# A change to a kernel

A Trainium2 kernel in raw Bass. Each change is traced through the code before it is run; then its result is given, and at the end why.

## The inputs

From the reference program:

~~~python
kernel_name = 'mk_gnn_preln_d4_gnn_r8_73d48a'
~~~

The reference program's inputs, by name, type and shape:

~~~text
x: float32 [6250, 64]
src: int32 [200000]
dst: int32 [200000]
edge_attr_64: float32 [200000, 64]
edge_weight: float32 [200000]
L0_gnn_W1: float32 [64, 64]
L0_gnn_b1: float32 [64]
L0_gnn_W2: float32 [64, 64]
L0_gnn_b2: float32 [64]
L0_gnn_G1: float32 [64, 64]
L0_gnn_g1: float32 [64]
L0_gnn_G2: float32 [64, 64]
L0_gnn_g2: float32 [64]
L1_gnn_W: float32 [64, 64]
L1_gnn_b: float32 [64]
L2_gnn_W: float32 [64, 64]
L2_gnn_b: float32 [64]
L3_gnn_Wl0: float32 [64, 64]
L3_gnn_bl0: float32 [64]
L3_gnn_Wr0: float32 [64, 64]
L3_gnn_Wl1: float32 [64, 64]
L3_gnn_bl1: float32 [64]
L3_gnn_Wr1: float32 [64, 64]
~~~

## The kernel

This version passes the check below. Parts that the changes do not touch are left out, as marked.

~~~python
import concourse.bass as bass
from concourse import mybir
from contextlib import ExitStack
P = 128
N_NODES, N_EDGES, D = 6250, 200000, 64
NW = -(-N_NODES // P)
NWP = NW + NW % 2
NODES = NW * P
DUMMY = NODES - 1
CH = 512
R = 8
EDGES = -(-N_EDGES // (R * P)) * R * P
TILES = EDGES // P
CHUNKS = EDGES // CH
QT = CH // P
CSTEPS = CHUNKS + NW - 1
# ... lines 17 to 22 stand in the diff
EPS = 1e-5
def ds(start, size):
    return bass.DynSlice(start, size)
def wait(eng, sem, value):
    if not isinstance(value, int) or value > 0:
        eng.wait_ge(sem, value)
def gnn_kernel(nc, x, edge_t, dst_tiles, src_tiles, src_rows, dst_rows, w_rows, w1g1, w2g2, b1g1, b2g2,
               w_gcn, w_l2, w_l0, w_r0, w_l1, w_r1, b_gcn, b_l2, b_l0, b_l1, out):
    f32, bf16, i32 = mybir.dt.float32, mybir.dt.bfloat16, mybir.dt.int32
    ALU, ACT, AX = mybir.AluOpType, mybir.ActivationFunctionType, mybir.AxisListType
    ctx = ExitStack()
    with ctx:
        def sb(name, shape, dt=f32):
            return ctx.enter_context(nc.sbuf_tensor(name, shape, dt))
        def sem(name):
# ... lines 38 to 48 stand in the diff
        scale1 = sb("scale1", [P, NWP])
        scale2 = sb("scale2", [P, NWP])
        scale3 = sb("scale3", [P, NWP])
        mean = sb("mean", [P, NWP])
        rstd = sb("rstd", [P, NWP])
        iota = sb("iota", [P, TSTEPS])
        dkey_c = sb("dkey_c", [P, CSTEPS * QT])
        dkey = sb("dkey", [P, TSTEPS])
# ... lines 57 to 67 stand in the diff
        drow_i = s1v[:, TILES:2 * TILES].bitcast(i32)
        wrow = s2v[:, 0:TILES]
        mask = s2v[:, TILES:2 * TILES]
        run = skey[:, 0:TILES]
        pos = accv[:, 0:TILES]
# ... lines 73 to 75 left out
        ident = sb("ident", [P, P])
        before = sb("before", [P, P])
        ones = sb("ones", [P, P])
        wcol = sb("wcol", [P, NW])
        wfirst = sb("wfirst", [P, NW])
        pidx = sb("pidx", [P, 1])
# ... lines 82 to 91 stand in the diff
        w2s = sb("w2s", [P, P])
        b1s = sb("b1s", [P, 1])
        b2s = H[:, 0:CH // D, :].rearrange("p a b -> p (a b)")
        b2t = H[:, CH // D:2 * CH // D, :].rearrange("p a b -> p (a b)")
        b2u = H[:, 2 * CH // D:3 * CH // D, :].rearrange("p a b -> p (a b)")
        b2b = sb("b2b", [P, CH], bf16)
        onesb = sb("onesb", [P, P], bf16)
# ... lines 99 to 119 stand in the diff
        s_v = sem("s_v")
        s_cnt, s_tot, s_wst, s_wind, s_wsum, s_win = (sem(n) for n in ("s_cnt", "s_tot", "s_wst", "s_wind", "s_wsum", "s_win"))
        s_slot, s_stg, s_sc = sem("s_slot"), sem("s_stg"), [sem(f"s_sc{i}") for i in range(2)]
        s_xc = [sem(f"s_xc{i}") for i in range(R0)]
        s_mm1, s_h1, s_mm2, s_sl, s_msg, s_oh0, s_scat, s_acc = (sem(n) for n in (
            "s_mm1", "s_h1", "s_mm2", "s_sl", "s_msg", "s_oh0", "s_scat", "s_acc"))
        s_dp, s_do, s_dm = sem("s_dp"), sem("s_do"), sem("s_dm")
        s_rec = sem("s_rec")
        s_idx, s_g = ([sem(f"{n}{i}") for i in range(2)] for n in ("s_idx", "s_g"))
# ... lines 129 to 134 stand in the diff
        s_tab, s_tst, s_fin, s_out = sem("s_tab"), sem("s_tst"), sem("s_fin"), sem("s_out")
        block = ctx.enter_context(nc.Block())
        N_WEIGHTS = 4 + 6 + 4
        PASSES = 4
        GROUPS = [list(range(g, min(g + 4, NWP // 2))) for g in range(0, NWP // 2, 4)]
        LINEARS = [1, 1, 2, 2]
        def load(eng, ap, top):
            _, values = nc.values_load_multi_w_load_instructions(
                ap, engines=[eng.engine], min_val=0, max_val=top,
                skip_runtime_bounds_check_because="counts of windows that have begun, the first of which always has, and steps at which they begin")
            return values
        def windows(eng, tab, s, n):
            return load(eng, tab[0:1, ds(s, n)], NW - 1)
        def less(a, b, top):
            return nc.s_assert_within(a - b, 0, top, skip_runtime_bounds_check_because="each step goes to a window or to a tile, and window w begins w steps or more after the first")
        @block.sync
        def _(sp):
# ... lines 152 to 163 left out
            def chunk(s, u, w):
                c = less(s, w, CHUNKS - 1)
                wait(sp, s_mm1, s - R0 + 1)
                sp.dma_start(xs[:, u, :], edge_t[ds(c, 1), :, :].rearrange("a p e -> (a p) e")).then_inc(s_xc[u], 16)
            for s, w in enumerate(windows(sp, dwin_c, 0, R0)):
                chunk(s, s, w)
            with sp.Fori(1, CSTEPS // R0, 1) as i:
                for u, w in enumerate(windows(sp, dwin_c, i * R0, R0)):
                    chunk(i * R0 + u, u, w)
            for p in range(2):
# ... lines 174 to 183 stand in the diff
                    sp.dma_start(idx_s[:, p, :], rows[:, ds((i * 2 + p) * R, R)]).then_inc(s_idx[p], 16)
                for p in range(2):
                    stage(0, p)
# ... lines 187 to 192 stand in the diff
            sp.dma_start(out[full * P:N_NODES, :], X[0:N_NODES - full * P, full, :]).then_inc(s_out, 16)
            sp.wait_ge(s_out, 32)
        @block.gpsimd
        def _(pool):
# ... lines 197 to 227 left out
            def gather(k, i, p):
                pool.wait_ge(s_idx[p], (i + (k * (TURNS // 2) + 1)) * 16)
                pool.sem_inc(s_begun, 1)
# ... lines 231 to 237 stand in the diff
                with pool.Fori(1, TURNS // 2, 1) as i:
                    for p in range(2):
                        gather(k, i, p)
        @block.scalar
        def _(act):
# ... lines 243 to 268 left out
            def linear(k):
                for g, pairs in enumerate(GROUPS):
                    for o in range(LINEARS[k]):
                        at_n[0] += 1
# ... lines 273 to 296 stand in the diff
                    if k < 2:
                        act.wait_ge(s_var, 3 + 2 * k)
                        sc = scale1 if k == 0 else scale2
# ... lines 300 to 312 stand in the diff
        def _(pe):
            pe.wait_ge(s_const, 6)
# ... lines 315 to 323 stand in the diff
                for j in range(0, steps, 512):
                    m = min(512, steps - j)
                    last = nc.tensor.matmul(ps[0:1, 4 + j // 512, 0:m], ones[0:NW, 0:1], s2v[0:NW, TILES + j:TILES + j + m],
                                            start=True, stop=True)
                last.then_inc(s_wsum, 1)
# ... lines 329 to 331 left out
            def up(s, u):
                wait(pe, s_h1, s - 1)
                pe.wait_ge(s_xc[u], 16 * (s // R0 + 1) if isinstance(s, int) else (s - u) * (16 // R0) + 16)
                for h in range(2):
                    last = nc.tensor.matmul(ps[:, 2 * (u % 2) + h, 0:CH // 2], w1s[:, h, :],
# ... lines 337 to 369 left out
            def degree(i, p, first, last):
                pe.wait_ge(s_do, i * 2 + (p + 1))
                for u in range(R):
                    ins = nc.tensor.matmul(ps[:, 7, 0:NW], ohd[:, u, :], ohw[:, u, :], start=first and u == 0,
                                           stop=last and u == R - 1, skip_group_check=True)
                ins.then_inc(s_dm, 1)
            at_n, ev_n = [0], [0]
            def linear(k):
# ... lines 378 to 389 left out
                for g in range(len(GROUPS)):
# ... lines 391 to 396 left out
                    for j in range(len(GROUPS[g])):
                        for o in range(n_op):
                            last = nc.tensor.matmul(ps[:, 4 + g % 2, j * P:(j + 1) * P], at[:, g % 2, o, j * P:(j + 1) * P],
                                                    wns[ws[o]][:, :], start=o == 0, stop=o == n_op - 1)
                    last.then_inc(s_y, 1)
                ev_n[0] += len(GROUPS)
            def add_up(k, i, p):
                pe.wait_ge(s_oh, i * 2 + (k * TURNS + p + 1))
                pe.wait_ge(s_g[p], i * (16 * R) + 16 * R * (k * (TURNS // 2) + 1))
                for u in range(R):
# ... lines 407 to 429 stand in the diff
            def link(ins):
                chain[0] += 1
                ins.then_inc(s_v, 1)
                dve.wait_ge(s_v, chain[0])
# ... lines 434 to 474 left out
            V.scalar_tensor_tensor(out=slot_i[:, :], in0=slot_i[:, :], scalar=float(TILES), in1=srow_i,
                                   op0=ALU.mult, op1=ALU.add).then_inc(s_slot, 1)
            dve.wait_ge(s_slot, 1)
            link(V.tensor_single_scalar(tmp_i, drow_i, 7, op=ALU.logical_shift_right))
# ... lines 479 to 484 stand in the diff
                link(V.tensor_copy(wst[:, 0:1], wst_i[:, 1:2]))
                link(V.tensor_scalar(wst[:, 1:2], wst[:, 0:1], float(last), pidx[0:NW, :], ALU.min, ALU.add))
                steps = CSTEPS if n == 0 else TSTEPS
# ... lines 488 to 494 stand in the diff
                    ins = V.tensor_single_scalar(tab[:, j:j + m], ps[0:1, 4 + j // 512, 0:m], -1.0, op=ALU.add)
                ins.then_inc(s_win, 1)
                dve.wait_ge(s_win, n + 1)
            def relay(w, n, q, steps, key):
                s = load(dve, wbeg[n][0:1, ds(w, 1)], steps // q - 1)[0]
                t = less(s, w, TILES // q - 1)
                to, of = s1v[:, ds(s * q, TILES)], s2v[:, ds(t * q, TILES)]
                if key:
                    ins = V.tensor_scalar(to, of, wfirst[:, ds(w, 1)], None, ALU.add)
                else:
                    ins = V.tensor_copy(to, of)
                ins.then_inc(s_lay2, 1)
# ... lines 507 to 595 left out
            def degree(i, p):
                t = i * 2 + p
                wait(dve, s_dm, t)
                wide = lambda v, n: v.rearrange("p (r a) -> p r a", a=1).broadcast_to([P, R, n])
                V.tensor_tensor(ohd, iota_q.broadcast_to([P, R, P]), wide(lo_f[:, ds(t * R, R)], P), ALU.is_equal)
                V.tensor_tensor(ohw[:, :, :], wcol[:, :].rearrange("p (a n) -> p a n", a=1).broadcast_to([P, R, NW]),
                                wide(hi_f[:, ds(t * R, R)], NW), ALU.is_equal).then_inc(s_dp, 1)
                dve.wait_ge(s_dp, t + 1)
                V.tensor_tensor(ohw[:, :, :], ohw[:, :, :], wide(wgt[:, ds(t * R, R)], NW), ALU.mult).then_inc(s_do, 1)
# ... lines 605 to 622 left out
            def degrees(sc, deg):
# ... lines 624 to 627 left out
                V.tensor_scalar(sc[:, :], sc[:, :], 1.0, None, ALU.add).then_inc(s_var, 1)
                var_n[0] += 1
                dve.wait_ge(s_std, var_n[0])
# ... lines 631 to 636 stand in the diff
                def onehot(i, p):
                    t = i * 2 + p
                    wait(dve, s_mm, k * TURNS + i * 2 + p - 1)
                    wide = lambda v: v.rearrange("p (r a) -> p r a", a=1).broadcast_to([P, R, P])
                    ins = V.tensor_tensor(oh[:, p, :, :], iota_q.broadcast_to([P, R, P]), wide(key[:, ds(t * R, R)]),
                                          ALU.is_equal)
                    if k == 1:
                        ins.then_inc(s_wt, 1)
                        dve.wait_ge(s_wt, t + 1)
                        ins = V.tensor_tensor(oh[:, p, :, :], oh[:, p, :, :], wide(swgt[:, ds(t * R, R)]), ALU.mult)
                    ins.then_inc(s_oh, 1)
                def add(i, p):
                    t = i * 2 + p
                    turn = i * 2 + (k * TURNS + p + 1)
                    if not isinstance(i, int):
                        turn = dve.snap(turn)
                    w = windows(dve, tab, t * R, R)
                    dve.wait_ge(s_mm, turn)
                    for u in range(R):
                        wait(dve, s_add[u - 1], turn if u else turn - 1)
                        to = ACC[:, ds(w[u], 1), 0:D].rearrange("p a b -> p (a b)")
                        V.tensor_tensor(to, to, ps[:, 2 * p + u // 4, D * (u % 4):D * (u % 4 + 1)], ALU.add).then_inc(s_add[u], 1)
# ... lines 659 to 680 stand in the diff
            degrees(scale1, scale3[:, :])
            V.memset(scale3[:, 0:1], 0.0).then_inc(s_op, 1)
# ... lines 683 to 690 stand in the diff
                                        op0=ALU.max, op1=ALU.add))
            layernorm()
            dve.wait_ge(s_dm, DEGREE_TURNS)
# ... lines 694 to 697 left out
            V.tensor_copy(ACC[:, :, 0:D], S1[:, :, :]).then_inc(s_tab, 1)
            spread(1)
            V.tensor_tensor(S1[:, :, :], ACC[:, :, 0:D], bc(scale2), ALU.mult).then_inc(s_op, 1)
            dve.wait_ge(s_op, 2)
            link(V.tensor_tensor(X[:, :, :], X[:, :, :], bias(bns[1], NWP), ALU.add))
            products(lambda ww, nw, y: V.tensor_tensor(X[:, ww, :], X[:, ww, :], y, ALU.add))
# ... lines 704 to 719 stand in the diff
def kernel(**inputs):
    import numpy as np
# ... lines 722 to 768 left out
~~~

## The check

Each version is built for the chip and then run in the instruction-level simulator with its race detector on. The run must end, and the outputs must be finite and agree with the reference within bounds. A version can fail by a data race, a semaphore race, a deadlock, NaN or inf, wrong values, a read of memory that it has not written, or a refusal by the build. The simulator fills memory that was never written with NaN and refuses most reads of bytes that still belong to an earlier tile.

## Change 1, to the kernel above

~~~diff
--- before.py
+++ after.py
@@ -17,6 +17,15 @@
 TSTEPS = TILES + NW - 1
 R0 = 4
 TURNS = TSTEPS // R
+BLOCKS = NW * NW
+BSTEPS = TILES + BLOCKS - 1
+G = 4
+UNITS = BSTEPS // G
+UNITS0 = TILES // R // 2 * 4
+ROWS = BSTEPS // P
+SPAN = 512
+TCH = -(-TILES // P)
+OVER = 65536 // NW + 1
 DEGREE_TURNS = TILES // R
 WIDE = 3328
 MW = D + 1
@@ -38,11 +47,13 @@
             return ctx.enter_context(nc.semaphore(name))
         records = nc.dram_tensor("records", (EDGES, 4), i32).ap()
         table = nc.dram_tensor("table", (NODES, D), f32).ap()
+        dense = nc.dram_tensor("dense", ((NW + 2) * P * NW, P), f32).ap()
+        places = nc.dram_tensor("places", (1, BSTEPS), i32).ap()
         X = sb("X", [P, NWP, D])
         H = sb("H", [P, NWP, D])
         ACC = sb("ACC", [P, NWP, MW])
-        s1v = sb("S1", [P, WIDE])
-        s2v = sb("S2", [P, WIDE])
+        s12 = sb("s12", [P, 2 * WIDE])
+        s1v, s2v = s12[:, 0:WIDE], s12[:, WIDE:2 * WIDE]
         S1 = s1v[:, 0:NWP * D].rearrange("p (a b) -> p a b", b=D)
         S2 = s2v[:, 0:NWP * D].rearrange("p (a b) -> p a b", b=D)
         count = sb("count", [P, NWP])
@@ -57,11 +68,12 @@
         dget = sb("dget", [P, TSTEPS], i32)
         rec = sb("rec", [P, TILES, 4], i32)
         recf = rec[:, :, :].bitcast(f32)
-        skey = sb("skey", [P, TSTEPS])
-        sget = sb("sget", [P, TSTEPS], i32)
-        swgt = sb("swgt", [P, TSTEPS])
-        hi_f = sb("hi_f", [P, TILES])
-        lo_f = sb("lo_f", [P, TILES])
+        laid = sb("laid", [P, 3 * TSTEPS])
+        skey = laid[:, 0:TSTEPS]
+        sget = laid[:, TSTEPS:2 * TSTEPS].bitcast(i32)
+        swgt = laid[:, 2 * TSTEPS:3 * TSTEPS]
+        hilo = sb("hilo", [P, 2 * TILES])
+        hi_f, lo_f = hilo[:, 0:TILES], hilo[:, TILES:2 * TILES]
         slot_i = sb("slot_i", [P, TILES], i32)
         accv = ACC[:, :, :].rearrange("p a b -> p (a b)")
         srow_i = s1v[:, 0:TILES].bitcast(i32)
@@ -82,10 +94,14 @@
         cnt = sb("cnt", [P, 2, NW])
         cex = sb("cex", [P, 2, NW])
         base = sb("base", [P, NW])
+        mark = sb("mark", [32, P])
+        block_at = sb("block_at", [32, P])
+        parts = sb("parts", [P, ROWS // 4 * 4 + TCH])
         wst_i = sb("wst_i", [NW, 4], i32)
         wst = sb("wst", [NW, 4])
-        wbeg = [sb(f"wbeg{i}", [1, NW], i32) for i in range(3)]
+        wbeg = [sb(f"wbeg{i}", [1, NW], i32) for i in range(2)]
         dwin_c = sb("dwin_c", [1, CSTEPS], i32)
+        place_s = dwin_c[:, 0:6 * G]
         dwin_t = sb("dwin_t", [1, TSTEPS], i32)
         swin_t = sb("swin_t", [1, TSTEPS], i32)
         w1s = sb("w1s", [P, 2, P])
@@ -99,21 +115,39 @@
         part = sb("part", [P, 3])
         wns = [sb(f"wn{i}", [P, P]) for i in range(6)]
         bns = [sb(f"bn{i}", [P, D]) for i in range(4)]
-        ring = sb("ring", [P, R0 * CH])
+        ring = sb("ring", [P, (UNITS - UNITS0) * G])
         xs = ring[:, 0:2 * CH].rearrange("p (r e) -> p r e", r=R0)
         h1 = ring[:, 2 * CH:4 * CH].rearrange("p (r e) -> p r e", r=2)
-        at = ring[:, :].rearrange("p (a b e) -> p a b e", a=2, b=2)
+        at = ring[:, 0:4 * CH].rearrange("p (a b e) -> p a b e", a=2, b=2)
         mlp = sb("mlp", [P, 2 * QT * (2 * D + MW)])
         quarters = lambda at, n: mlp[:, at * 2 * QT:(at + n) * 2 * QT].rearrange("p (a q d) -> p a q d", a=2, q=QT)
         sl, th, msg = quarters(0, D), quarters(D, D), quarters(2 * D, MW)
         ohd = mlp[:, 0:R * P].rearrange("p (r n) -> p r n", r=R)
+        bone_iota = mlp[:, R * P:R * P + G * P].bitcast(bf16).rearrange("p (n j) -> p n j", j=2 * G)
         wgt = dkey_c[:, 0:TILES]
         idx_s = sb("idx_s", [P, 2, R], i32)
         rec_s = sb("rec_s", [P, 2, R, 4], i32)
         got = sb("got", [P, 2, R, D])
         oh = sb("oh", [P, 2, R, P])
         oh0 = oh[:, 0, :, :].rearrange("p (a q) n -> p a q n", q=QT)
+        hone = oh[:, 1, :, :].rearrange("p a b -> p (a b)")[:, 0:2 * R * NW].bitcast(bf16).rearrange(
+            "p (r k u n) -> p r k u n", r=2, k=2, u=R)
+        bhi = s12[0:NW, 2 * WIDE - NW * 16:2 * WIDE].bitcast(bf16).rearrange("p (w n) -> p w n", w=NW)
+        blo = s12[0:NW, 2 * WIDE - NW * 80:2 * WIDE - NW * 16].bitcast(bf16).rearrange("p (w n) -> p w n", w=NW)
         ohw = sb("ohw", [P, R, NW])
+        flat = recf.rearrange("p t k -> p (t k)")
+        same = flat[:, 0:BSTEPS + 1]
+        sums = flat[:, BSTEPS + 1:BSTEPS + 1 + 2 * G * P].rearrange("p (r j n) -> p r j n", r=2, j=G)
+        bone = flat[:, BSTEPS + 1 + 2 * G * P:BSTEPS + 1 + 4 * G * P].bitcast(bf16).rearrange(
+            "p (r n j) -> p r n j", r=2, j=2 * G)
+        bkey = [slot_i[:, :].bitcast(bf16).rearrange("p (u j) -> p u j", j=2 * G),
+                ring[:, :].bitcast(bf16).rearrange("p (u j) -> p u j", j=2 * G)]
+        tt = s12[:, 0:3 * TCH * P].rearrange("p (k c e) -> p k c e", k=3, c=TCH)
+        sel = s12[:, 3 * TCH * P:3 * TCH * P + 2 * SPAN].rearrange("p (r n) -> p r n", r=2)
+        tmp = [H[:, SPAN // D * i:SPAN // D * (i + 1), :].rearrange("p a b -> p (a b)") for i in range(6)]
+        HALF = NW // 2 + 1
+        strips = [(flat[:, 0:HALF * P], flat[:, HALF * P:NW * P]),
+                  (laid[:, 0:HALF * P], hilo[:, 0:(NW - HALF) * P])]
         ps = ctx.enter_context(nc.psum_tensor("ps", [P, 8, 512], f32))
         s_w, s_x, s_dt, s_st, s_rows = sem("s_w"), sem("s_x"), sem("s_dt"), sem("s_st"), sem("s_rows")
         s_const, s_pc = sem("s_const"), sem("s_pc")
@@ -129,6 +163,13 @@
         s_oh, s_mm, s_add = sem("s_oh"), sem("s_mm"), [sem(f"s_add{i}") for i in range(R)]
         s_wt = sem("s_wt")
         s_key, s_lay, s_lay2, s_kept = sem("s_key"), sem("s_lay"), sem("s_lay2"), sem("s_kept")
+        s_hp, s_hm, s_bh, s_bhm, s_pre, s_prem = (sem(n) for n in ("s_hp", "s_hm", "s_bh", "s_bhm", "s_pre", "s_prem"))
+        s_cast, s_tr, s_te, s_ex, s_exm, s_sel, s_selm = (sem(n) for n in (
+            "s_cast", "s_tr", "s_te", "s_ex", "s_exm", "s_sel", "s_selm"))
+        s_pl, s_pld, s_pls = sem("s_pl"), [sem(f"s_pld{i}") for i in range(2)], sem("s_pls")
+        s_bo, s_bm, s_bs, s_bw = sem("s_bo"), sem("s_bm"), sem("s_bs"), [sem(f"s_bw{i}") for i in range(2)]
+        s_strip, s_pd, s_pe = [sem(f"s_strip{i}") for i in range(2)], sem("s_pd"), sem("s_pe")
+        s_fetched = sem("s_fetched")
         s_begun, s_placed = sem("s_begun"), sem("s_placed")
         s_var, s_std = sem("s_var"), sem("s_std")
         s_op, s_tp, s_at, s_y, s_ev = sem("s_op"), sem("s_tp"), sem("s_at"), sem("s_y"), sem("s_ev")
@@ -174,10 +215,9 @@
                 sp.wait_ge(s_sc[p], 16 * R * (TILES // R // 2))
             sp.wait_ge(s_kept, 1)
             sp.dma_start(rec[:, :, :], records.rearrange("(p t) k -> p t k", p=P)).then_inc(s_rec, 16)
-            for k in range(PASSES):
+            for k in range(2):
                 sp.wait_ge(s_tab, k + 1)
-                of = [S1, S1, H, H][k]
-                sp.dma_start(table.rearrange("(w p) f -> p w f", p=P), of[:, 0:NW, :]).then_inc(s_tst, 16)
+                sp.dma_start(table.rearrange("(w p) f -> p w f", p=P), S1[:, 0:NW, :]).then_inc(s_tst, 16)
                 rows = sget if k == 1 else dget
                 def stage(i, p):
                     wait(sp, s_mm, k * TURNS + i * 2 + p - 1)
@@ -187,6 +227,22 @@
                 with sp.Fori(1, TURNS // 2, 1) as i:
                     for p in range(2):
                         stage(i, p)
+            for r in range(2):
+                sp.wait_ge(s_bw[r], 16 * G * (UNITS // 2))
+            sp.wait_ge(s_tab, 3)
+            def strip(kk, w, r):
+                if kk or not isinstance(w, int) or w > 1:
+                    sp.wait_ge(s_pd, w + (NW * kk - 1))
+                rows = dense[ds(w * (P * NW), P * NW), :].rearrange("(p s) n -> p (s n)", p=P)
+                sp.dma_start(strips[r][0], rows[:, 0:HALF * P]).then_inc(s_strip[r], 16)
+                sp.dma_start(strips[r][1], rows[:, HALF * P:NW * P]).then_inc(s_strip[r], 16)
+            for kk in range(2):
+                strip(kk, 0, 0)
+                strip(kk, 1, 1)
+                strip(kk, 2, 0)
+                with sp.Fori(1, NW // 2, 1) as i:
+                    strip(kk, i * 2 + 1, 1)
+                    strip(kk, i * 2 + 2, 0)
             sp.wait_ge(s_fin, 1)
             full = N_NODES // P
             sp.dma_start(out[0:full * P, :].rearrange("(w p) f -> p w f", p=P), X[:, 0:full, :]).then_inc(s_out, 16)
@@ -231,7 +287,7 @@
                 for u in range(R):
                     pool.indirect_dma_start(got[:, p, u, :], None, table,
                                             bass.IndirectOffsetOnAxis(ap=idx_s[:, p, u:u + 1], axis=0)).then_inc(s_g[p], 16)
-            for k in range(PASSES):
+            for k in range(2):
                 pool.wait_ge(s_tst, 16 * (k + 1))
                 for p in range(2):
                     gather(k, 0, p)
@@ -273,24 +329,19 @@
                         act.wait_ge(s_tp, at_n[0])
                         n = len(pairs) * P
                         nc.scalar.activation(at[:, g % 2, o, 0:n], ps[:, 2 * (g % 2) + o, 0:n], ACT.Copy).then_inc(s_at, 1)
-            lay_n = [0]
-            def relay(to, of, key):
-                def linked(ins):
-                    lay_n[0] += 1
-                    ins.then_inc(s_lay, 1)
-                    act.wait_ge(s_lay, lay_n[0])
-                linked(nc.scalar.activation(s2v[:, 0:TILES], of, ACT.Copy))
-                with act.Fori(0, NW, 1) as w:
-                    s = load(act, wbeg[2][0:1, ds(w, 1)], TSTEPS - 1)[0]
-                    src_at = s2v[:, ds(less(s, w, TILES - 1), TILES)]
-                    if key:
-                        ins = nc.scalar.activation(s1v[:, ds(s, TILES)], src_at, ACT.Identity, bias=wfirst[:, ds(w, 1)])
-                    else:
-                        ins = nc.scalar.activation(s1v[:, ds(s, TILES)], src_at, ACT.Copy)
-                    ins.then_inc(s_lay, 1)
-                    act.wait_ge(s_lay, w + (lay_n[0] + 1))
-                lay_n[0] += NW
-                linked(nc.scalar.activation(to, s1v[:, 0:TSTEPS], ACT.Copy))
+            def write(n, q):
+                slot = n % 2 if isinstance(n, int) else (q // G + 1) % 2
+                at_rows = load(act, place_s[0:1, q:q + G], (NW + 1) * P * NW - 1)
+                act.wait_ge(s_bs, n * G + G)
+                for j in range(G):
+                    act.dma_start(dense[ds(at_rows[j], P * NW), :].rearrange("(p s) n -> p (s n)", p=P)[:, 0:P],
+                                  sums[:, slot, j, :]).then_inc(s_bw[slot], 16)
+            def writes(n, count, m):
+                act.dma_start(place_s[0:1, 0:count * G], places[0:1, ds(n * G - G, count * G)]).then_inc(s_pls, 16)
+                act.wait_ge(s_pls, m * 16 + 16)
+                act.sem_inc(s_fetched, 1)
+                for v in range(count):
+                    write(n - 1 + v, v * G)
             for k in range(PASSES):
                 if k < 3:
                     std(2 + 2 * k if k < 2 else 6)
@@ -300,13 +351,26 @@
                         nc.scalar.activation(sc[:, :], sc[:, :], ACT.Sqrt).then_inc(s_std, 1)
                 if k == 0:
                     linear(0)
-                    act.wait_ge(s_rec, 16)
-                    act.wait_ge(s_tst, 16)
-                    act.wait_ge(s_tab, 1)
-                    flat = lambda v: v.rearrange("p t a -> p (t a)")
-                    relay(skey[:, :], flat(rec[:, :, 0:1]), True)
-                    relay(sget[:, :], flat(rec[:, :, 1:2]), False)
-                    relay(swgt[:, :], flat(recf[:, :, 2:3]), False)
+                    for g in range(0, BSTEPS, SPAN):
+                        act.wait_ge(s_pl, g // SPAN + 1)
+                        m = min(SPAN, BSTEPS - g)
+                        act.dma_start(places[0:1, g:g + m], tmp[4 + g // SPAN % 2][0:1, 0:m].bitcast(i32)).then_inc(s_pld[g // SPAN % 2], 16)
+                    for p in range(2):
+                        act.wait_ge(s_pld[p], 16 * ((-(-BSTEPS // SPAN) + 1 - p) // 2))
+                    act.dma_start(place_s[0:1, G:4 * G], places[0:1, 0:3 * G]).then_inc(s_pls, 16)
+                    act.wait_ge(s_pls, 16)
+                    for v in range(3):
+                        write(v, (v + 1) * G)
+                    with act.Fori(1, DEGREE_TURNS // 2, 1) as i:
+                        writes(i * 4, 4, i)
+                elif k == 1:
+                    with act.Fori(1, TURNS // 2, 1) as i:
+                        writes(i * 6 + (UNITS0 - 6), 6, i + (DEGREE_TURNS // 2 - 1))
+                    last = DEGREE_TURNS // 2 + TURNS // 2 - 1
+                    act.dma_start(place_s[0:1, 0:G], places[0:1, BSTEPS - G:BSTEPS]).then_inc(s_pls, 16)
+                    act.wait_ge(s_pls, last * 16 + 16)
+                    write(UNITS - 1, 0)
+                    linear(k)
                 else:
                     linear(k)
         @block.tensor
@@ -315,9 +379,26 @@
             pe.wait_ge(s_cnt, 1)
             nc.tensor.matmul(ps[:, 0, 0:NW], before[:, :], cnt[:, 0, :], start=True, stop=False)
             nc.tensor.matmul(ps[:, 0, 0:NW], ones[:, :], cex[:, 0, :], start=False, stop=True).then_inc(s_tot, 1)
+            def blocks(i, p, first, last):
+                pe.wait_ge(s_hp, i * 2 + (p + 1))
+                for u in range(R):
+                    ins = nc.tensor.matmul(ps[0:NW, 3, 0:NW], hone[:, p, 0, u, :], hone[:, p, 1, u, :], start=first and u == 0,
+                                           stop=last and u == R - 1, skip_group_check=True)
+                ins.then_inc(s_hm, 1)
             pe.wait_ge(s_cnt, 2)
             nc.tensor.matmul(ps[0:NW, 1, 0:1], cex[:, 0, :], ones[:, 0:1], start=True, stop=True)
             nc.tensor.matmul(ps[0:NW, 2, 0:1], cex[:, 1, :], ones[:, 0:1], start=True, stop=True).then_inc(s_tot, 1)
+            blocks(0, 0, True, False)
+            blocks(0, 1, False, False)
+            with pe.Fori(1, TILES // R // 2, 1) as i:
+                blocks(i, 0, False, False)
+                blocks(i, 1, False, True)
+            pe.wait_ge(s_bh, 1)
+            for w in range(NW):
+                ins = nc.tensor.matmul(ps[0:32, 0, 0:P], bhi[:, w, :], blo[:, w, :], start=w == 0, stop=w == NW - 1)
+            ins.then_inc(s_bhm, 1)
+            pe.wait_ge(s_pre, 1)
+            nc.tensor.matmul(ps[0:32, 0, P:P + 1], before[0:32, 0:32], part[0:32, 0:1], start=True, stop=True).then_inc(s_prem, 1)
             for n, steps in enumerate((CSTEPS, TSTEPS, TSTEPS)):
                 pe.wait_ge(s_wind, n + 1)
                 nc.tensor.matmul(ps[0:1, 3, 0:NW], wst[:, 1:2], ident[0:NW, 0:NW], start=True, stop=True)
@@ -407,23 +488,86 @@
                     ins = nc.tensor.matmul(ps[:, 2 * p + u // 4, D * (u % 4):D * (u % 4 + 1)], oh[:, p, u, :], got[:, p, u, :],
                                            start=True, stop=True)
                 ins.then_inc(s_mm, 1)
-            for k in range(PASSES):
-                if k == 0:
-                    linear(0)
+            def layout():
+                pe.wait_ge(s_cast, 1)
+                for k in range(3):
+                    if k == 2:
+                        pe.wait_ge(s_te, 1)
+                    for c in range(TCH):
+                        m = min(P, TILES - c * P)
+                        last = nc.tensor.transpose(ps[0:m, 4 * (k % 2) + c // 4, c % 4 * P:c % 4 * P + P],
+                                                   recf[:, c * P:c * P + m, k], ident[:, :])
+                    last.then_inc(s_tr, 1)
+                pe.wait_ge(s_te, 3)
+                pe.wait_ge(s_ex, 1)
+                for j in range(0, BSTEPS, 512):
+                    m = min(512, BSTEPS - j)
+                    last = nc.tensor.matmul(ps[:, j // 512, 0:m], ones[0:32, :], same[0:32, j:j + m], start=True, stop=True)
+                last.then_inc(s_exm, 1)
+                n_ex, n_sel = 1, 0
+                for steps, keys in ((BSTEPS, 2), (TSTEPS, 3)):
+                    for g in range(0, steps, SPAN):
+                        m = min(SPAN, steps - g)
+                        n_ex += 1
+                        pe.wait_ge(s_ex, n_ex)
+                        rows = 32 if keys == 2 else NW
+                        nc.tensor.matmul(ps[:, 6, 0:m], ones[0:rows, :], tmp[3][0:rows, 0:m], start=True, stop=True).then_inc(s_exm, 1)
+                        for c in range(TCH):
+                            n_sel += 1
+                            pe.wait_ge(s_sel, n_sel)
+                            r = min(P, TILES - c * P)
+                            for k in range(keys):
+                                last = nc.tensor.matmul(ps[:, k, 0:m], tt[0:r, k, c, :], sel[0:r, c % 2, 0:m],
+                                                        start=c == 0, stop=c == TCH - 1, skip_group_check=True)
+                            last.then_inc(s_selm, 1)
+            def unit(n, v):
+                pe.wait_ge(s_bo, n + 1)
+                wait(pe, s_bs, n * G - G)
+                for j in range(G):
+                    ins = nc.tensor.matmul(ps[:, 4 + v % 2, j * P:(j + 1) * P], bone[:, v % 2, :, j], bone[:, v % 2, :, G + j],
+                                           start=True, stop=True)
+                ins.then_inc(s_bm, 1)
+            linear(0)
+            layout()
+            for p in range(2):
+                add_up(0, 0, p)
+                unit(2 * p, 0)
+                unit(2 * p + 1, 1)
+                degree(0, p, p == 0, False)
+            with pe.Fori(1, DEGREE_TURNS // 2, 1) as i:
                 for p in range(2):
-                    add_up(k, 0, p)
-                    if k == 0:
-                        degree(0, p, p == 0, False)
-                if k == 0:
-                    with pe.Fori(1, DEGREE_TURNS // 2, 1) as i:
-                        for p in range(2):
-                            add_up(k, i, p)
-                            degree(i, p, False, p == 1)
-                with pe.Fori(DEGREE_TURNS // 2 if k == 0 else 1, TURNS // 2, 1) as i:
-                    for p in range(2):
-                        add_up(k, i, p)
-                if k:
-                    linear(k)
+                    add_up(0, i, p)
+                    unit(i * 4 + 2 * p, 0)
+                    unit(i * 4 + 2 * p + 1, 1)
+                    degree(i, p, False, p == 1)
+            with pe.Fori(DEGREE_TURNS // 2, TURNS // 2, 1) as i:
+                for p in range(2):
+                    add_up(0, i, p)
+            for p in range(2):
+                add_up(1, 0, p)
+            with pe.Fori(1, TURNS // 2, 1) as i:
+                for p in range(2):
+                    add_up(1, i, p)
+                    for v in range(3):
+                        unit(i * 6 + (UNITS0 - 6 + 3 * p + v), p + v)
+            linear(1)
+            def strip(kk, w, r, m):
+                pe.wait_ge(s_strip[r], m * 32 + 32 * (kk * (NW // 2 + 1 - r) + 1))
+                wait(pe, s_pe, w + (NW * kk - 1))
+                for v in range(NW):
+                    of = strips[r][v // HALF]
+                    v0 = v % HALF * P
+                    ins = nc.tensor.matmul(ps[:, 6 + r, 0:D], of[:, v0:v0 + P], H[:, v, :], start=v == 0, stop=v == NW - 1)
+                ins.then_inc(s_pd, 1)
+            for kk in range(2):
+                pe.wait_ge(s_tab, 3 + kk)
+                strip(kk, 0, 0, 0)
+                strip(kk, 1, 1, 0)
+                strip(kk, 2, 0, 1)
+                with pe.Fori(1, NW // 2, 1) as i:
+                    strip(kk, i * 2 + 1, 1, i)
+                    strip(kk, i * 2 + 2, 0, i + 1)
+                linear(2 + kk)
         @block.vector
         def _(dve):
             chain = [0]
@@ -479,6 +623,51 @@
             link(V.tensor_copy(pos, tmp_i))
             tally(pos)
             dve.wait_ge(s_tot, 2)
+            wide3 = lambda v: v.rearrange("p (r a) -> p r a", a=1).broadcast_to([P, R, NW])
+            wcol_r = wcol[:, :].rearrange("p (a n) -> p a n", a=1).broadcast_to([P, R, NW])
+            def blocks(i, p):
+                t = i * 2 + p
+                wait(dve, s_hm, t - 1)
+                V.tensor_tensor(hone[:, p, 0, :, :], wcol_r, wide3(hi_f[:, ds(t * R, R)]), ALU.is_equal)
+                V.tensor_tensor(hone[:, p, 1, :, :], wcol_r, wide3(pos[:, ds(t * R, R)]), ALU.is_equal).then_inc(s_hp, 1)
+            blocks(0, 0)
+            blocks(0, 1)
+            with dve.Fori(1, TILES // R // 2, 1) as i:
+                blocks(i, 0)
+                blocks(i, 1)
+            dve.wait_ge(s_hm, TILES // R)
+            link(V.tensor_copy(cex[0:NW, 0, :], ps[0:NW, 3, 0:NW]))
+            link(V.memset(cex[0:NW, 1, 0:1], 0.0))
+            link(V.tensor_tensor_scan(cex[0:NW, 1, 1:NW], ones[0:NW, 0:NW - 1], cex[0:NW, 0, 0:NW - 1], 0.0, ALU.mult, ALU.add))
+            link(V.tensor_copy(wst[:, 0:1], ps[0:NW, 1, 0:1]))
+            bt_i = base[0:NW, :].bitcast(i32)
+            link(V.tensor_scalar(bt_i, cex[0:NW, 1, :], wst[:, 0:1], None, ALU.add))
+            link(V.tensor_single_scalar(bt_i, bt_i, 7, op=ALU.logical_shift_right))
+            link(V.tensor_copy(cex[0:NW, 0, :], bt_i))
+            link(V.tensor_scalar(cex[0:NW, 0, :], cex[0:NW, 0, :], float(TILES - 1), None, ALU.min))
+            link(V.tensor_scalar(cex[0:NW, 1, :], wcol[0:NW, :], 1.0, None, ALU.mult))
+            link(V.tensor_scalar(part[0:NW, 0:1], pidx[0:NW, :], float(NW), None, ALU.mult))
+            link(V.tensor_scalar(cex[0:NW, 1, :], cex[0:NW, 1, :], part[0:NW, 0:1], None, ALU.add))
+            link(V.tensor_tensor(bt_i, cex[0:NW, 0, :], cex[0:NW, 1, :], ALU.add))
+            step_i = wfirst[0:NW, :].bitcast(i32)
+            link(V.tensor_single_scalar(step_i, bt_i, P - 1, op=ALU.bitwise_and))
+            link(V.tensor_copy(cex[0:NW, 0, :], step_i))
+            link(V.tensor_single_scalar(step_i, bt_i, 7, op=ALU.logical_shift_right))
+            link(V.tensor_copy(cex[0:NW, 1, :], step_i))
+            V.tensor_tensor(blo, iota[0:NW, 0:P].rearrange("p (a n) -> p a n", a=1).broadcast_to([NW, NW, P]),
+                            cex[0:NW, 0, :].rearrange("p (r a) -> p r a", a=1).broadcast_to([NW, NW, P]), ALU.is_equal)
+            V.tensor_tensor(bhi, iota[0:NW, 0:32].rearrange("p (a n) -> p a n", a=1).broadcast_to([NW, NW, 32]),
+                            cex[0:NW, 1, :].rearrange("p (r a) -> p r a", a=1).broadcast_to([NW, NW, 32]),
+                            ALU.is_equal).then_inc(s_bh, 1)
+            dve.wait_ge(s_bhm, 1)
+            link(V.tensor_copy(mark[:, :], ps[0:32, 0, 0:P]))
+            link(V.tensor_tensor_scan(block_at[:, :], ones[0:32, :], mark[:, :], 0.0, ALU.mult, ALU.add))
+            V.tensor_copy(part[0:32, 0:1], block_at[:, P - 1:P]).then_inc(s_pre, 1)
+            dve.wait_ge(s_prem, 1)
+            link(V.tensor_copy(part[0:32, 1:2], ps[0:32, 0, P:P + 1]))
+            link(V.tensor_scalar(block_at[:, :], block_at[:, :], part[0:32, 1:2], -1.0, ALU.add, ALU.add))
+            for j in range(ROWS // 4 * 4 + TCH):
+                V.tensor_scalar(parts[:, j:j + 1], pidx[:, :], float(P * (j - ROWS // 4 * 4)), None, ALU.add)
             for n, (bank, shift, last) in enumerate(((2, 9, CHUNKS - 1), (2, 7, TILES - 1), (1, 7, TILES - 1))):
                 link(V.tensor_copy(wst_i[:, 0:1], ps[0:NW, bank, 0:1]))
                 link(V.tensor_single_scalar(wst_i[:, 1:2], wst_i[:, 0:1], shift, op=ALU.logical_shift_right))
@@ -488,7 +677,8 @@
                 V.tensor_scalar(s2v[0:NW, TILES:TILES + steps], iota[0:NW, 0:steps], wst[:, 1:2], None,
                                 ALU.is_ge).then_inc(s_wind, 1)
                 dve.wait_ge(s_wsum, n + 1)
-                V.tensor_copy(wbeg[n][:, :], ps[0:1, 3, 0:NW])
+                if n < 2:
+                    V.tensor_copy(wbeg[n][:, :], ps[0:1, 3, 0:NW])
                 tab = (dwin_c, dwin_t, swin_t)[n]
                 for j in range(0, steps, 512):
                     m = min(512, steps - j)
@@ -631,6 +821,119 @@
                 link(V.reciprocal(sc[:, :], sc[:, :]))
                 link(V.tensor_tensor(sc[:, :], sc[:, :], mean[:, :], ALU.mult))
             bias = lambda b, nw: b[:, :].rearrange("p (a d) -> p a d", a=1).broadcast_to([P, nw, D])
+            def layout():
+                dve.wait_ge(s_rec, 16)
+                for k in range(2):
+                    ins = V.tensor_copy(recf[:, :, k:k + 1], rec[:, :, k:k + 1])
+                ins.then_inc(s_cast, 1)
+                dve.wait_ge(s_tst, 16)
+                for k in range(3):
+                    dve.wait_ge(s_tr, k + 1)
+                    b, full = 4 * (k % 2), TCH // 4 * 4
+                    V.tensor_copy(tt[:, k, 0:full, :].rearrange("p c e -> p (c e)"),
+                                  ps[:, b:b + TCH // 4, :].rearrange("p a b -> p (a b)"))
+                    m = TILES - full * P
+                    V.tensor_copy(tt[0:m, k, full, :], ps[0:m, b + TCH // 4, 0:P]).then_inc(s_te, 1)
+                dve.wait_ge(s_te, 3)
+                def spanned(rows, table, h, n):
+                    return (rows.rearrange("p (h n) -> p h n", n=P), table[:, :].rearrange("p (a n) -> p a n", a=1).broadcast_to([32, n, P]),
+                            ident[0:32, h:h + n].rearrange("p (h a) -> p h a", a=1).broadcast_to([32, n, P]), ALU.mult)
+                V.tensor_tensor(*spanned(same[0:32, 0:BSTEPS], mark, 0, ROWS)).then_inc(s_ex, 1)
+                dve.wait_ge(s_exm, 1)
+                link(V.memset(same[:, BSTEPS:BSTEPS + 1], 0.0))
+                for j in range(0, BSTEPS, 512):
+                    m = min(512, BSTEPS - j)
+                    ins = V.tensor_scalar(same[:, j:j + m], ps[:, j // 512, 0:m], -1.0, 1.0, ALU.mult, ALU.add)
+                link(ins)
+                n_ex, n_sel = 1, 0
+                t_tile, t_a, t_b, t_rows = tmp[0:4]
+                a_i, b_i = t_a.bitcast(i32), t_b.bitcast(i32)
+                for steps, keys in ((BSTEPS, 2), (TSTEPS, 3)):
+                    for g in range(0, steps, SPAN):
+                        m = min(SPAN, steps - g)
+                        n_ex += 1
+                        e = ps[:, 6, 0:m]
+                        if keys == 2:
+                            V.tensor_tensor(*spanned(t_rows[0:32, 0:m], block_at, g // P, m // P)).then_inc(s_ex, 1)
+                            dve.wait_ge(s_exm, n_ex)
+                            link(V.scalar_tensor_tensor(out=t_tile[:, 0:m], in0=e, scalar=-1.0, in1=iota[:, 0:m],
+                                                        op0=ALU.mult, op1=ALU.add))
+                            col = ROWS // 4 * 4 - g // P
+                        else:
+                            V.tensor_scalar(t_rows[0:NW, 0:m], iota[0:NW, g:g + m], wst[:, 1:2], None, ALU.is_ge).then_inc(s_ex, 1)
+                            dve.wait_ge(s_exm, n_ex)
+                            link(V.tensor_scalar(t_a[:, 0:m], e, -1.0, None, ALU.add))
+                            link(V.scalar_tensor_tensor(out=t_tile[:, 0:m], in0=t_a[:, 0:m], scalar=-1.0, in1=iota[:, g:g + m],
+                                                        op0=ALU.mult, op1=ALU.add))
+                            col = ROWS // 4 * 4
+                        for c in range(TCH):
+                            wait(dve, s_selm, n_sel - 1)
+                            n_sel += 1
+                            V.tensor_scalar(sel[:, c % 2, 0:m], t_tile[:, 0:m], parts[:, col + c:col + c + 1], None,
+                                            ALU.is_equal).then_inc(s_sel, 1)
+                        if keys == 2:
+                            link(V.tensor_copy(a_i[:, 0:m], e))
+                            link(V.tensor_single_scalar(a_i[:, 0:m], a_i[:, 0:m], OVER, op=ALU.mult))
+                            link(V.tensor_single_scalar(a_i[:, 0:m], a_i[:, 0:m], 16, op=ALU.logical_shift_right))
+                            link(V.tensor_copy(t_b[:, 0:m], a_i[:, 0:m]))
+                            link(V.scalar_tensor_tensor(out=t_a[:, 0:m], in0=t_b[:, 0:m], scalar=-float(NW), in1=e,
+                                                        op0=ALU.mult, op1=ALU.add))
+                            dve.wait_ge(s_selm, n_sel)
+                            for k, window in ((0, t_b), (1, t_a)):
+                                u = 0
+                                while u < m // G:
+                                    u0 = g // G + u
+                                    tab = int(u0 >= UNITS0)
+                                    n = min(m // G - u, (UNITS if tab else UNITS0) - u0)
+                                    to = bkey[tab][:, u0 - tab * UNITS0:u0 - tab * UNITS0 + n, G * k:G * k + G]
+                                    by = lambda v: v[:, u * G:(u + n) * G].rearrange("p (u j) -> p u j", j=G)
+                                    ins = V.scalar_tensor_tensor(out=to, in0=by(window), scalar=-float(P), in1=by(ps[:, k, :]),
+                                                                 op0=ALU.mult, op1=ALU.add)
+                                    u += n
+                            link(ins)
+                            spare_i, spare = sel[:, 0, 0:m].bitcast(i32), sel[:, 1, 0:m]
+                            link(V.tensor_copy(spare_i, iota[:, 0:m]))
+                            link(V.tensor_single_scalar(spare_i, spare_i, 2 * G - 1, op=ALU.bitwise_and))
+                            link(V.tensor_copy(spare, spare_i))
+                            place = tmp[4 + g // SPAN % 2]
+                            link(V.scalar_tensor_tensor(out=t_a[:, 0:m], in0=t_a[:, 0:m], scalar=float(P * NW), in1=t_b[:, 0:m],
+                                                        op0=ALU.mult, op1=ALU.add))
+                            link(V.scalar_tensor_tensor(out=t_a[:, 0:m], in0=t_a[:, 0:m], scalar=-float(NW * P * NW), in1=spare,
+                                                        op0=ALU.add, op1=ALU.subtract))
+                            link(V.tensor_tensor(t_rows[:, 0:m], same[:, g + 1:g + 1 + m], t_a[:, 0:m], ALU.mult))
+                            link(V.tensor_tensor(t_a[:, 0:m], t_a[:, 0:m], t_rows[:, 0:m], ALU.subtract))
+                            wait(dve, s_pld[g // SPAN % 2], g // SPAN // 2 * 16)
+                            V.scalar_tensor_tensor(out=place[:, 0:m].bitcast(i32), in0=t_a[:, 0:m], scalar=float(NW * P * NW),
+                                                   in1=spare, op0=ALU.add, op1=ALU.add).then_inc(s_pl, 1)
+                            dve.wait_ge(s_pl, g // SPAN + 1)
+                        else:
+                            link(V.tensor_scalar(t_a[:, 0:m], t_a[:, 0:m], -float(P), None, ALU.mult))
+                            dve.wait_ge(s_selm, n_sel)
+                            V.tensor_tensor(skey[:, g:g + m], ps[:, 0, 0:m], t_a[:, 0:m], ALU.add)
+                            V.tensor_copy(sget[:, g:g + m], ps[:, 1, 0:m])
+                            link(V.tensor_copy(swgt[:, g:g + m], ps[:, 2, 0:m]))
+                V.tensor_copy(bone_iota, iota[:, 0:P].rearrange("p (n a) -> p n a", a=1).broadcast_to([P, P, 2 * G]))
+                link(V.memset(sums[:, 1, G - 1:G, :], 0.0))
+            def unit_ones(n, v, tab):
+                wait(dve, s_bm, n - 1)
+                V.tensor_tensor(bone[:, v % 2, :, :], bone_iota,
+                                bkey[tab][:, ds(n - tab * UNITS0, 1), :].broadcast_to([P, P, 2 * G]),
+                                ALU.is_equal).then_inc(s_bo, 1)
+            def unit_add(n, v):
+                dve.wait_ge(s_bm, n + 1)
+                if isinstance(n, int):
+                    wait(dve, s_bw[v % 2], n // 2 * (16 * G))
+                else:
+                    dve.wait_ge(s_bw[v % 2], (n - (v % 2)) * (8 * G))
+                for j in range(G):
+                    wait(dve, s_bs, n * G + j)
+                    prev = sums[:, v % 2, j - 1, :] if j else sums[:, (v + 1) % 2, G - 1, :]
+                    V.scalar_tensor_tensor(out=sums[:, v % 2, j, :], in0=prev, scalar=same[:, ds(n * G + j, 1)],
+                                           in1=ps[:, 4 + v % 2, j * P:(j + 1) * P], op0=ALU.mult, op1=ALU.add).then_inc(s_bs, 1)
+            def unit(n, v, tab):
+                unit_ones(n, v, tab)
+                if not isinstance(n, int) or n:
+                    unit_add(n - 1, v + 1)
             def spread(k):
                 tab = swin_t if k == 1 else dwin_t
                 key = skey if k == 1 else dkey
@@ -659,22 +962,45 @@
                 onehot(0, 0)
                 onehot(0, 1)
                 if k == 0:
+                    unit(0, 0, 0)
                     degree(0, 0)
+                    unit(1, 1, 0)
                 add(0, 0)
                 if k == 0:
+                    unit(2, 0, 0)
+                    unit(3, 1, 0)
                     degree(0, 1)
                     with dve.Fori(1, DEGREE_TURNS // 2, 1) as i:
+                        n = i * 4
+                        onehot(i, 0)
+                        unit(n, 0, 0)
+                        add(i - 1, 1)
+                        unit(n + 1, 1, 0)
+                        degree(i, 0)
+                        onehot(i, 1)
+                        unit(n + 2, 0, 0)
+                        add(i, 0)
+                        unit(n + 3, 1, 0)
+                        degree(i, 1)
+                    with dve.Fori(DEGREE_TURNS // 2, TURNS // 2, 1) as i:
                         onehot(i, 0)
                         add(i - 1, 1)
-                        degree(i, 0)
                         onehot(i, 1)
                         add(i, 0)
-                        degree(i, 1)
-                with dve.Fori(DEGREE_TURNS // 2 if k == 0 else 1, TURNS // 2, 1) as i:
-                    onehot(i, 0)
-                    add(i - 1, 1)
-                    onehot(i, 1)
-                    add(i, 0)
+                else:
+                    with dve.Fori(1, TURNS // 2, 1) as i:
+                        n = i * 6 + (UNITS0 - 6)
+                        onehot(i, 0)
+                        unit(n, 0, 1)
+                        add(i - 1, 1)
+                        unit(n + 1, 1, 1)
+                        unit(n + 2, 0, 1)
+                        onehot(i, 1)
+                        unit(n + 3, 1, 1)
+                        add(i, 0)
+                        unit(n + 4, 0, 1)
+                        unit(n + 5, 1, 1)
+                    unit_add(UNITS - 1, UNITS - 1)
                 add(TURNS // 2 - 1, 1)
                 dve.wait_ge(s_add[R - 1], (k + 1) * TURNS)
             link(V.tensor_scalar(scale3[:, :], count[:, :], 1.0, None, ALU.add))
@@ -683,8 +1009,8 @@
             sc1 = lambda ww, nw: scale1[:, ww].rearrange("p (w a) -> p w a", a=1).broadcast_to([P, nw, D])
             products(lambda ww, nw, y: V.tensor_tensor(S1[:, ww, :], y, sc1(ww, nw), ALU.mult))
             V.tensor_copy(ACC[:, :, 0:D], S1[:, :, :]).then_inc(s_tab, 1)
+            layout()
             spread(0)
-            dve.wait_ge(s_lay, 3 * (NW + 2))
             link(V.tensor_tensor(S1[:, :, :], ACC[:, :, 0:D], bc(scale1), ALU.mult))
             link(V.tensor_tensor(S1[:, :, :], S1[:, :, :], bias(bns[0], NWP), ALU.add))
             link(V.scalar_tensor_tensor(out=X[:, :, :], in0=S1[:, :, :], scalar=0.0, in1=X[:, :, :],
@@ -704,16 +1030,24 @@
             layernorm()
             link(V.tensor_scalar(scale3[:, :], count[:, :], 1.0, None, ALU.max))
             link(V.reciprocal(scale3[:, :], scale3[:, :]))
-            V.memset(ACC[:, :, :], 0.0).then_inc(s_tab, 1)
+            V.memset(S1[:, NW:NWP, :], 0.0).then_inc(s_tab, 1)
             dve.wait_ge(s_tab, 3)
-            spread(2)
-            V.tensor_tensor(S1[:, :, :], ACC[:, :, 0:D], bc(scale3), ALU.mult).then_inc(s_op, 1)
+            def means(kk):
+                def window(w, r):
+                    dve.wait_ge(s_pd, w + (NW * kk + 1))
+                    V.tensor_scalar(S1[:, ds(w, 1), :].rearrange("p a b -> p (a b)"), ps[:, 6 + r, 0:D], scale3[:, ds(w, 1)],
+                                    None, ALU.mult).then_inc(s_pe, 1)
+                window(0, 0)
+                with dve.Fori(0, NW // 2, 1) as i:
+                    window(i * 2 + 1, 1)
+                    window(i * 2 + 2, 0)
+                dve.wait_ge(s_pe, NW * (kk + 1))
+                V.memset(mean[:, 0:1], 0.0).then_inc(s_op, 1)
+            means(0)
             products(lambda ww, nw, y: V.tensor_tensor(S2[:, ww, :], y, bias(bns[2], nw), ALU.add))
             link(V.tensor_scalar(H[:, :, :], S2[:, :, :], 0.0, None, ALU.max))
-            V.memset(ACC[:, :, :], 0.0).then_inc(s_tab, 1)
-            dve.wait_ge(s_tab, 4)
-            spread(3)
-            V.tensor_tensor(S1[:, :, :], ACC[:, :, 0:D], bc(scale3), ALU.mult).then_inc(s_op, 1)
+            V.memset(mean[:, 0:1], 0.0).then_inc(s_tab, 1)
+            means(1)
             link(V.tensor_tensor(X[:, :, :], X[:, :, :], bias(bns[3], NWP), ALU.add))
             products(lambda ww, nw, y: V.tensor_tensor(X[:, ww, :], X[:, ww, :], y, ALU.add))
             V.memset(mean[:, 0:1], 0.0).then_inc(s_fin, 1)
~~~

### Trace

**Step 1, the hunks in order.**
- Constants: NW=49, NWP=50, TILES=1568, TSTEPS=1616, TURNS=202, BSTEPS=1568+2400=3968, UNITS=992, UNITS0=392, ROWS=31, TCH=13.
- DRAM `dense` and `places`; `s12` joins the S1/S2 buffers; `laid` and `hilo` join skey/sget/swgt and hi/lo.
- New `mark`, `block_at`, `parts`; `wbeg` shrinks to 2; `place_s` aliases `dwin_c`; `ring` becomes 2400 wide.
- Aliases `hone`, `bhi`, `blo`, `same`, `sums`, `bone`, `bkey`, `tt`, `sel`, `tmp`, `strips`; new semaphores.
- SP: gather passes drop from 4 to 2; `strip` loads follow. Pool: 2 passes.
- ACT: `relay` goes; `write`/`writes` send `sums` to `dense`.
- PE: `blocks`, `layout`, `unit`, `strip`; banks 0-7.
- DVE: block counting, `layout`, `unit_*`, `means`; `s_lay` wait removed.

**Step 2, shapes of the aliases.** `flat` holds 6272 words: `same` 0-3969, `sums` to 4993, `bone` to 6017. `bkey[0]` is 3136 bf16 = 392*8; `bkey[1]` is 4800 = 600*8. `tt` ends at 4992 and `sel` at 6016 of 6656. `bone_iota` ends at 1536 of the 1544 in `mlp`. Strips need 3200+3072 words: `flat` gives exactly 6272, `laid` 4848 and `hilo` 3136. All fit. A full SBUF total cannot be formed from the printed lines.

**Step 3, block counting.** `blo` covers words 2736-5872 of `s12` on 49 partitions, over parts of `drow_i` and `wrow`. Are those still wanted? `drow_i` was last seen in the shift before `tally(pos)`; later readers, and the first write of `wfirst` (used here as scratch), lie in omitted lines and are not guessed. PE `blocks` accumulates in bank 3 under `s_hp`, and DVE copies it after `s_hm` 196. Banks 1 and 2, read later by the window loop, stay untouched. The largest step is 1567+2400=3967; 3967>>7=30, inside 32 rows.

**Step 4, `layout`.** Is `same` written over `rec` while PE transposes read it? `dve.wait_ge(s_tr, k + 1)` for k=2 precedes it. The third transpose set reuses banks 0-3 after `s_te` 1. For `sel`, chunk 0 of a group shares a slot with chunk 12 of the last group; `dve.wait_ge(s_selm, n_sel)` at each group's end covers that. Division by 49: 2400*1338/65536 has fraction about 0.999 at block 2400, so the floor is right, and the product stays below 2^24. bf16 keys are exact on 0-127, and a key outside cannot round into that range. Each VectorE instruction there has one PSUM tensor input, as the Trainium skill's PSUM page requires.

**Step 5, `places` and writes.** Eight spans, four per `s_pld`; ACT waits 64 on both. ACT writes units 0,1,2, then i=1 gives 3-6 and i=97 ends at 390. Pass 1: i=1 gives 391-396 with `m`=98, wait 99*16; i=100 ends at 990; the last wait is 199*16 for unit 991. Slot parity `(q // G + 1) % 2` gives 1 for unit 3 and for unit 391. Do spare places collide? Residue modulo 8 repeats two units later, and `s_bw` is waited before that slot is refilled. Highest row: 49*6272+7 plus 6272, inside 51*6272.

**Step 6, `unit` ordering.** PE waits `s_bs >= 4n-4`, so unit n-2 has left bank 4+n%2. DVE waits `s_bm >= n-1` before rewriting `bone`. `unit_add(391)` waits 390*32 = 195*64, the 195 earlier odd units. In a middle trip, DVE `unit(n+1)` needs PE unit n, whose ones came from the DVE call before it. No cycle appears. Each add waits for the preceding `s_bs`, closing the read of `prev`.

**Step 7, strips, first trips.** SP loads w=0 into slot 0, w=1 into slot 1, and w=2 into slot 0 after `s_pd >= 1`. Before them it waits 16*4*496 on both `s_bw`, so `dense` is complete; `s_tab` 3 follows both spread passes, so the overlaid buffers are free. A middle trip, w=21: `s_pd >= 20` means strip 19, the previous user of slot 1, is done.

**Step 8, strips, the boundary of kk.** Is slot 0 free when kk=1 begins? Windows run 0-48, an odd count. The last trip i=23 loads w=47 in slot 1 and w=48 in slot 0. SP next calls `strip(1, 0, 0)`, again slot 0. Its wait is `sp.wait_ge(s_pd, w + (NW * kk - 1))` = 0+49-1 = 48.

`s_pd` reaches 48 when PE finishes window 47. Window 48 raises it to 49 and reads `strips[0]`. So the new DMA into `flat` may start while PE reads window 48 there. Alternation fails because two successive loads share slot 0.

**Step 9, other lines that could order it.** SP's only `s_tab` wait here is `sp.wait_ge(s_tab, 3)`, before both rounds; there is none for 4. PE waits `s_tab` 4 before its own kk=1 strips, which does not hold SP back. `s_strip` is waited on only by PE.

Window 48's own load was released at `s_pd >= 47`. It moves about 3 MB, while PE needs only window 47's strip to release the next load. The two loads into slot 0 can thus also overlap each other. The Trainium skill's DMA page states that two DMAs through the same engine are not ordered, so queue position does not save the write pair.

As a side effect, PE's wait for 25*32=800 on `s_strip[0]` can be met partly by the following strip's increments. This is a semaphore race with the same cause.

**Step 10, PSUM at the same boundary.** PE kk=1, w=0 uses bank 6 with `s_pe >= 48`, though window 48 also used bank 6. Here another line closes it: `dve.wait_ge(s_pe, NW * (kk + 1))` precedes the later `s_tab` increment, and PE waits for `s_tab` 4. The `s_strip` totals, 25 strips in slot 0 and 24 in slot 1, agree with `NW // 2 + 1 - r`.

**Step 11, weighing.** The unit pipeline and layout close on printed lines; omitted lines leave `drow_i`, `wrow` and `wfirst` open. The unguarded reload of slot 0 at `strip(1, 0, 0)` has no ordering on any schedule. The overlap of bytes comes first, the shared `s_strip[0]` count second. The forecast is a data race on `strips[0]`, in `flat`, between the load for kk=1, w=0 and window 48's load or its PE read.

Verdict before the run: it fails with a data race (chance of passing: 6 in 100).

### Result

The version failed with a data race.

~~~text
RaceCondition: Single-core race (core 0)
WRITE(rec) without proper synchronization with prior op READ(rec) which is PE instruction #18118, but this WRITE is only synchronized with PE instructions through #18117. The current op is SDMA packets on HWDGE queue of SP (qSPDynamicHW) engines 0,1,2,3,4,5,6,7,8,9,10,11,12,13,14,15 (#965 on engine 0).
Prior Instruction I-3045 :  PE Matmult wait:S[s_pe]>=R[PE_tmp_3042] out=[dt.float32@ps_set+3072:[[4096, 128], [1, 64]]] in=[dt.float32@H_set:[[3200, 128], [1, 64]], dt.float32@rec_set:[[6272, 128], [1, 128]]] start_tensor_calc=True stop_tensor_calc=False tile_size=(128, 128) tile_position=(0, 0) 
Current Instruction I-304 :  SP DMACopy wait:S[s_pd]>=48 out=[dt.float32@rec_set:[[6272, 128], [1, 3200]]] in=[dt.float32@dense_set:[[6272, 128], [1, 3200]]] queue=qSPDynamicHW mode=Copy oob_is_err=True cce_op=AluOpType.bypass single_packet=False ant_dge_precooked=True  update:S[s_strip0]+=16
~~~

## Trying a fix

Step 8 found this fault: I-304 is the `strip(1, 0, 0)` load into `rec`, released at `s_pd` 48; I-3045 is window 48's matmul reading `rec`, PE instruction #18118 against #18117 covered. The repair has to make that one load wait for 49, `NW * kk`.

~~~diff
--- before.py
+++ after.py
@@ -233,5 +233,5 @@
             def strip(kk, w, r):
                 if kk or not isinstance(w, int) or w > 1:
-                    sp.wait_ge(s_pd, w + (NW * kk - 1))
+                    sp.wait_ge(s_pd, NW * kk if isinstance(w, int) and w == 0 else w + (NW * kk - 1))
                 rows = dense[ds(w * (P * NW), P * NW), :].rearrange("(p s) n -> p (s n)", p=P)
                 sp.dma_start(strips[r][0], rows[:, 0:HALF * P]).then_inc(s_strip[r], 16)
~~~

At 49 window 48 has finished both its wait for 800 on `s_strip[0]` and its reads, so the reload and its increments come after them. Window 48 needs nothing from the second round, so no cycle arises. Loads w=1 and w=2 keep 49 and 50, which are right for their slots. What remains is the untested second round and the numerical comparison of the dense sums, which the race hid; their counts agree on the printed lines. Chance of passing: 85 in 100.

The patched version passed the check.

The patched version passed, so the simulator finds the restart ordered and the second round's values agree. It was not run on a chip. The patch cures the fault: the one load that lacked order now waits for 49, and every other wait keeps its value. It gives up only the early start of that load, which was the fault itself, and no part of the change. Step 10 finds the similar PSUM wait closed by another line, so no second place needs mending.

## Why change 1 failed

The rule `w + (NW * kk - 1)` holds only where a slot's previous user is at least two windows back. NW is odd, so the restart at slot 0 breaks that. Before the change `rec` was loaded once, and the staging wait `k * TURNS + i * 2 + p - 1` was right across passes because TURNS, 202, is even.

A chip would be harmed too: here PE and SP's DMA are ordered only by semaphores, so PE could multiply by bytes of the wrong strip.

The trace in hindsight. The forecast was right. Step 8 decided it, and it holds.

In step 9, "The two loads into slot 0 can thus also overlap each other." holds by the printed waits: window 48's load is released at `s_pd >= 47` and the next load into slot 0 at `s_pd >= 48`, which needs only window 47's strip, so the first may still be unfinished. The message names only the PE read.

The shared `s_strip[0]` count of 800 in step 9 is a real second fault with the same cause. The following strip's increments were ordered neither after PE's wait nor after the increments which that wait counts. The message does not report it, and the patched version lacks it. Step 3 rested on left-out lines for `drow_i`, `wrow` and `wfirst`; the pass closes that doubt for the simulator.

To carry over. When a two-slot loop over an odd number of items is run again from slot 0, check the wait at the restart: the slot's last user is one item back, not two, so the count must be one higher there unless another line already orders the restart after that user.
